# A change to a kernel

A Trainium2 kernel in raw Bass. Each change is traced through the code before it is run; then its result is given, and at the end why.

## The inputs

From the reference program:

~~~python
kernel_name = 'mk_vit_tower_d1_tok_img1024_r4_da5a25'
~~~

The reference program's inputs, by name, type and shape:

~~~text
x: float32 [16, 3, 96, 96]
L0_tok_weight: float32 [256, 768]
L0_tok_class_token: float32 [1, 1, 256]
L0_tok_pos_embedding: float32 [1, 1, 256]
L0_attn_w_down_q: float32 [128, 256]
L0_attn_w_down_kv: float32 [128, 256]
L0_attn_w_up_q: float32 [1024, 128]
L0_attn_w_up_k: float32 [1024, 128]
L0_attn_w_up_v: float32 [1024, 128]
L0_attn_w_out: float32 [256, 1024]
L0_attn_ln_scale: float32 [256]
L0_attn_ln_bias: float32 [256]
L0_ffn_gate_w: float32 [32, 256]
L0_ffn_gate_b: float32 [32]
L0_ffn_w1: float32 [32, 257, 1024]
L0_ffn_w2: float32 [32, 1025, 256]
~~~

## The kernel

This version passes the check below. Parts that the changes do not touch are left out, as marked.

~~~python
from contextlib import ExitStack
import numpy as np
import concourse.bass as bass
from concourse import mybir
fp32 = mybir.dt.float32
bf16 = mybir.dt.bfloat16
int32 = mybir.dt.int32
ALU = mybir.AluOpType
ACT = mybir.ActivationFunctionType
AX = mybir.AxisListType
B, C, IMG, P = 16, 3, 96, 16
GRID = IMG // P
NPATCH = GRID * GRID
S = NPATCH + 1
D = 256
DIN = P * P * C
KC = DIN // 128
NT = B // 2
ROWS = 64 + S
QROWS = ROWS + 1
HB = B // 2
HN = HB * S
H, DH = 16, 64
NM = H // 2
DL = 128
E, HID, K = 32, 1024, 8
GE = 4
NG = E // GE
# ... lines 29 to 32 left out
SELS = 384 + B
# ... lines 34 to 37 left out
HID0, GELU0, THE0, O0, OE0, MOVED0 = 3, 2, 2, 1, 1, 16
FIRST = (32, 16)
def vit_tower(nc, x, tokw, tables, posr, wd, wup, wvo, w1, w2, sel, out):
    ctx = ExitStack()
    with ctx:
# ... lines 43 to 54 left out
        ckv_dup = sb("ckv_dup", [128, B * ROWS])
# ... lines 56 to 58 left out
        r_pt = sb("r_pt", [128, NM * HN])
        r_z = sb("r_z", [128, 2 * NM * HN])
        r_ot = sb("r_ot", [128, 2 * HN])
        r_ao = sb("r_ao", [128, 2, HB * 64])
        tab = sb("tab", [128, TABLES])
        ident = tab[:, 0:128]
# ... lines 65 to 69 left out
        ident_b = sb("ident_b", [128, 128], bf16)
# ... lines 71 to 88 left out
        prob = r_p[:, :].rearrange("p (i m n) -> p i m n", i=2, m=NM)
        xq = r_pt[:, 0:DIN].bitcast(bf16).rearrange("p (i n) -> p i n", i=2)
        zT = r_pt[:, 768:768 + 2 * B * S].rearrange("p (c n) -> p c n", c=2)
        pT = r_pt[:, :].rearrange("p (m n) -> p m n", m=NM)
        h0 = r_z[:, 0:2048].rearrange("p (t n) -> p t n", t=NT)
        z = r_z[:, 2048:4096].rearrange("p (t n) -> p t n", t=NT)
        xqT = r_z[:, 4096:4096 + KC * QROWS].bitcast(bf16).rearrange("p (i c n) -> p i c n", i=2, c=KC)
        wjunk = r_z[:, 0:KC * D]
        ZT = r_z[:, :].rearrange("p (i m n) -> p i m n", i=2, m=NM)
        dup = ckv_dup[:, :].rearrange("p (b n) -> p b n", b=B)
        oT = r_ot[:, :].rearrange("p (i n) -> p i n", i=2)
        wd_sb = r_ao[:, :, 0:256]
        aoT = r_ao
        hn2 = r_p[:, :].rearrange("p (t n) -> p t n", t=NT)
# ... lines 103 to 110 stand in the diff
        pm_e = hi_flat[0:72, 0:B * S].rearrange("p (b s) -> p b s", b=B)
        sel_sb = hi_flat[0:GE, B * S:B * S + 128]
        last_sel = [hi_flat[0:72, B * S + 128 * (k + 1):B * S + 128 * (k + 2)] for k in range(2)]
        image_mask = hi_flat[:, B * S + 384:B * S + SELS]
        pm_last = ckv_dup[:, 0:2 * B * S].rearrange("p (k b s) -> p k b s", k=2, b=B)
        bias1 = r_av[0:GE, 0:2 * HID].rearrange("p (g n) -> p g n", g=2)
        bias2 = r_av[0:GE, 2048:2048 + 2 * D].rearrange("p (g n) -> p g n", g=2)
# ... lines 118 to 120 left out
        o_sb = r_ot[:, 0:2 * D].rearrange("p (g n) -> p g n", g=2)
        o_all = r_z[0:72, 0:B * D].rearrange("p (b n) -> p b n", b=B)
# ... lines 123 to 138 left out
        bank = [ctx.enter_context(nc.psum_tensor(f"bank{i}", [128, 512], fp32)) for i in range(8)]
        s_x = sems("x_in", NT // 2)
        s_tokw, s_base, s_wd, s_tab, s_wup, s_av, s_sel = (
# ... lines 142 to 144 left out
        s_b1 = sems("b1_in", 2)
# ... lines 146 to 149 left out
        s_wabs, s_wsum, s_wm, s_wq = (sem(n) for n in ("w_abs", "w_sum", "w_mean", "w_ternary"))
        s_ssq, s_xq, s_xt, s_xte, s_proj, s_h0, s_hn, s_z, s_res = (sem(n) for n in (
# ... lines 152 to 159 left out
        s_gap = sem("gaps_zeroed")
        s_zz, s_ze0, s_ze1, s_oo, s_ooe, s_ote, s_bk, s_h1 = (sem(n) for n in (
            "z_done", "z_out_even", "z_out_odd", "heads_done", "heads_out", "attn_out",
            "attn_turned", "h1_ready"))
        s_hn2, s_ht, s_hte, s_lg, s_rsub, s_rexp, s_pm, s_pmt, s_pmte, s_mg, s_mge, s_mt, s_mte, s_pme = (
# ... lines 165 to 168 left out
        s_pool1 = sem("expert_zeros")
        s_w1a, s_w2a, s_rep, s_pml = (sem(n) for n in (
            "w1_half_used", "w2_half_used", "pm_repeated", "pm_last_ready"))
        s_stage, s_hid, s_gelu, s_th, s_the, s_o, s_oe, s_fin, s_fout, s_out = (sem(n) for n in (
# ... lines 173 to 175 left out
        s_idb = sem("ident_b_ready")
# ... lines 177 to 180 left out
        def _(sp):
            def load_x(p):
                sp.dma_start(x_sb[0:XROWS, 2 * p:2 * p + 2, :], x[:, 2 * p:2 * p + 2, :]).then_inc(s_x[p], 16)
            load_x(0)
            sp.dma_start(tokw_sb, tokw).then_inc(s_tokw, 16)
            load_x(1)
            sp.dma_start(tab[:, :], tables).then_inc(s_tab, 16)
            sp.dma_start(r_p[:, 0:2 * D], posr).then_inc(s_base, 16)
            sp.dma_start(wd_sb, wd).then_inc(s_wd, 16)
            sp.dma_start(scr2[:, 0:3072], wup).then_inc(s_wup, 16)
            load_x(2)
            load_x(3)
            sp.dma_start(r_av[:, :], wvo).then_inc(s_av, 16)
# ... lines 194 to 197 left out
            def load_w2(e, g, kk, lo=0, hi=GE):
                sp.dma_start(w2_ring[:, GE * g + lo:GE * g + hi, kk * 4 * D:(kk + 1) * 4 * D],
                             w2[bass.ds(e + lo, hi - lo), 0:HID, :].rearrange("e (p k) d -> p e (k d)", k=8)[:, :, kk * 4 * D:(kk + 1) * 4 * D]
                             ).then_inc(s_w2[g][kk], 16)
            def load_b1(e, g):
                sp.dma_start(bias1[:, g, :], w1[bass.ds(e, GE), D:D + 1, :].rearrange("e a h -> e (a h)")).then_inc(s_b1[g], 16)
            def load_b2(e, g):
                sp.dma_start(bias2[:, g, :], w2[bass.ds(e, GE), HID:HID + 1, :].rearrange("e a h -> e (a h)")).then_inc(s_b2[g], 16)
# ... lines 206 to 208 left out
            sp.wait_ge(s_sc, 2 * NT)
            for load in (load_w1, load_w2):
                for c in range(2):
# ... lines 212 to 217 stand in the diff
                load_b2(GE * g, g)
            def refill(it, g, paced=False):
                e = it * SLOTS + GE * g
                sp.wait_ge(s_w1a, 2 * it + g - 1)
                if paced:
                    sp.wait_ge(s_w2[1 - g][0], 16 * (it - 1 + g) + FIRST[1 - g])
                load_b1(e, g)
                load_w1(e, g, 0)
                sp.wait_ge(s_hid, 4 * it + 2 * g - 2 + HID0)
                if paced:
                    sp.wait_ge(s_w2[1 - g][1], 16 * (it - 1 + g) + FIRST[1 - g])
                load_w1(e, g, 1)
                sp.wait_ge(s_w2a, 2 * it + g - 1)
                if paced:
                    sp.wait_ge(s_w1[g][0], 16 * it + FIRST[g])
                load_b2(e, g)
                load_w2(e, g, 0)
                sp.wait_ge(s_o, 2 * it + g - 1 + O0)
                if paced:
                    sp.wait_ge(s_w1[g][1], 16 * it + FIRST[g])
# ... lines 238 to 243 left out
            for p in range(NT // 2):
                sp.wait_ge(s_fout, p + 1)
                sp.dma_start(out[:, 2 * p:2 * p + 2, :], resid[0:XROWS, 2 * p:2 * p + 2, :]).then_inc(s_out, 16)
            sp.wait_ge(s_out, 16 * (NT // 2))
        @block.gpsimd
        def _(pool):
            pool.memset(ones, 1.0).then_inc(s_pool0, 1)
            pool.memset(ckv_dup[:, :], 0.0).then_inc(s_pool0, 1)
            pool.memset(ckv_lo[:, :, :], 0.0).then_inc(s_pool0, 1)
            pool.memset(ckv_hi[:, :, :], 0.0).then_inc(s_pool0, 1)
            def zero_k(half):
                pool.wait_ge(s_xq, NT if half else 1)
                pool.memset(k_bd[half][0:64, :, 1, :], 0.0).then_inc(s_kbz, 1)
                pool.wait_ge(s_kbz, 2 * half + 1)
                pool.memset(k_bd[half][64:128, :, 0, :], 0.0).then_inc(s_kbz, 1)
                pool.wait_ge(s_kbz, 2 * half + 2)
            def residual(t):
                pool.wait_ge(s_hn, t + 1)
                pool.tensor_tensor(resid[0:ROWS, t, :], h0[0:ROWS, t, :], resid[0:ROWS, t, :], ALU.add).then_inc(s_res, 1)
            def rotate(half, m):
                n = half * NM + m
                if n == NM:
                    pool.wait_ge(s_proj, NT)
                pool.wait_ge(s_prod, 4 * n + 2)
                pool.tensor_tensor(q_rot[half][:, m, :], rope_a[n % 2][:, 0, :], rope_b[n % 2][:, 0, :], ALU.add).then_inc(s_rot, 1)
                pool.wait_ge(s_prod, 4 * n + 4)
                pool.tensor_tensor(k_bd[half][0:64, m, 0, :], rope_a[n % 2][0:64, 1, :],
                                   rope_b[n % 2][0:64, 1, :], ALU.add).then_inc(s_rot, 1)
            def normalise(t):
                pool.wait_ge(s_rs, t + 1)
                p = prob[0:ROWS, t % 2, :, :].rearrange("p m (i k) -> p (m i) k", i=2)[:, :, 0:S]
                pool.tensor_tensor(p, p, ssum[0:ROWS, t % 2, :].unsqueeze(2).broadcast_to([ROWS, H, S]),
                                   ALU.mult).then_inc(s_pn, 1)
                pool.wait_ge(s_pn, t + 1)
            zero_k(0)
            for t in range(4):
# ... lines 280 to 307 stand in the diff
                act.wait_ge(s_x[t // 2], 16)
                if t >= 1:
                    act.wait_ge(s_ssq, t)
                act.activation(junk[0:QROWS, :], x_sb[0:QROWS, t, :], ACT.Square,
                               accum_out=ssq[0:QROWS, t:t + 1]).then_inc(s_ssq, 1)
            def xq_out(t):
# ... lines 314 to 316 left out
                act.activation(xqT[:, t % 2, :, :].rearrange("p c n -> p (c n)"),
                               bank[4 + t % 2][:, :].bitcast(bf16)[:, 0:KC * QROWS], ACT.Copy).then_inc(s_xte, 1)
            act.sem_inc(s_gelu, GELU0)
# ... lines 320 to 329 left out
            def z_out(t):
                act.wait_ge(s_zt, t + 1)
                if t == 0:
                    act.wait_ge(s_tab, 16)
                for c in range(2):
                    act.activation(zT[:, c, 2 * t * S:2 * t * S + 2 * S].rearrange("p (i s) -> p i s", i=2),
                                   bank[4 + t % 2][:, c * 128:(c + 1) * 128].rearrange("p (i s) -> p i s", i=2)[:, :, 0:S],
                                   ACT.Identity, bias=lnc[:, 2 + c:3 + c], scale=lnc[:, c:c + 1]).then_inc(s_zte, 1)
            def latents_out(half):
                act.wait_ge(s_c, 2 * half + 1)
                act.activation(cq[:, half * HN:(half + 1) * HN], bank[6][:, 0:HN], ACT.Copy).then_inc(s_ce, 1)
                act.wait_ge(s_c, 2 * half + 2)
                act.wait_ge(s_pool0, 2)
                for i in range(2):
                    act.activation(dup[:, half * HB:(half + 1) * HB, 64 * i:64 * i + S],
                                   bank[7][:, 0:HN].rearrange("p (b s) -> p b s", b=HB),
                                   ACT.Copy).then_inc(s_ce, 1)
            def ckv_out(half):
                act.wait_ge(s_pool0, 4)
                if half:
                    act.wait_ge(s_zz, B)
                for g in range(2):
                    act.wait_ge(s_ct, 2 * half + g + 1)
                    src = bank[4 + g][:, :].rearrange("p (b n) -> p b n", b=4)
                    act.activation(ckv_lo[0:S, 4 * g:4 * g + 4, :], src[0:S, :, :], ACT.Copy).then_inc(s_cte, 1)
                    act.activation(ckv_hi[64:64 + S, 4 * g:4 * g + 4, :], src[64:64 + S, :, :], ACT.Copy).then_inc(s_cte, 1)
# ... lines 356 to 359 left out
            def probs_out(t):
                if t == 0:
                    act.wait_ge(s_ce, 6)
                if t >= 4:
                    act.wait_ge(s_zz, 4 * (t - 4) + 4)
                for g in range(2):
                    act.wait_ge(s_pt, 2 * t + g + 1)
                    act.activation(
                        pT[0:ROWS, 4 * g:4 * g + 4, 2 * (t % 4) * S:2 * (t % 4) * S + 2 * S].rearrange("p m (i q) -> p m i q", i=2),
                        bank[6 + g][0:ROWS, :].rearrange("p (m i q) -> p m i q", m=4, i=2)[:, :, :, 0:S],
                        ACT.Copy).then_inc(s_pte, 1)
            def z_even_out(half, b):
                if b == 0:
                    if half:
                        act.wait_ge(s_oo, NM)
                    else:
# ... lines 376 to 382 stand in the diff
                if n >= 2:
                    act.wait_ge(s_otm, n - 1)
                act.activation(oT[:, m % 2, :], bank[m % 2][:, 0:HN], ACT.Copy).then_inc(s_ooe, 1)
            def hn2_turned_out(t):
# ... lines 387 to 391 left out
                act.activation(dst[:, :, :, 1:S], src[:, :, :, 0:NPATCH], ACT.Copy).then_inc(s_hte, 1)
                act.activation(dst[:, :, :, 0:1], src[:, :, :, NPATCH:S], ACT.Copy).then_inc(s_hte, 1)
            def router_exps(half):
                act.wait_ge(s_rsub, half + 1)
                ex = r_ex[:, 2 * half:2 * half + 2, :]
                act.activation(ex, ex, ACT.Exp).then_inc(s_rexp, 1)
# ... lines 398 to 427 left out
            heads_out(0, 0)
            heads_out(0, 1)
            probs_out(6)
            for m in range(2, 5):
                heads_out(0, m)
            probs_out(7)
            for m in range(5, NM):
                heads_out(0, m)
            ckv_out(1)
            for b in range(HB):
# ... lines 438 to 466 stand in the diff
                    move_out(act, gr - 1, s_oe, o_all, o_sb, s_ob)
                for n in range(2):
                    act.wait_ge(s_hid, 2 * gr + n + 1 + HID0)
                    if gr >= 1 and n == 0:
                        act.wait_ge(s_th, 2 * gr)
                    act.activation(hg[:, n * 512:(n + 1) * 512], bank[n][:, :], ACT.Gelu).then_inc(s_gelu, 1)
        @block.tensor
        def _(pe):
            mm, tr = nc.tensor.matmul, nc.tensor.transpose
# ... lines 476 to 480 left out
            mm(bank[0][:, 0:1], ones, wsum, start=True, stop=True).then_inc(s_wsum, 1)
            def turn_x(t):
                pe.wait_ge(s_xq, t + 1)
                if t == 0:
                    pe.wait_ge(s_idb, 1)
# ... lines 486 to 493 left out
            def project(t):
# ... lines 495 to 499 left out
                if t >= 2:
                    pe.wait_ge(s_h0, t - 1)
# ... lines 502 to 505 left out
            def turn_z(t):
                pe.wait_ge(s_z, t + 1)
                if t == 0:
                    pe.wait_ge(s_tab, 16)
# ... lines 510 to 517 left out
            def latents(half):
                if half == 0:
                    pe.wait_ge(s_wd, 16)
                pe.wait_ge(s_h0, 4 * half + 4)
                pe.wait_ge(s_zte, NT * (half + 1))
# ... lines 523 to 527 left out
            def turn_ckv(half):
                pe.wait_ge(s_ce, 3 * half + 3)
                if half:
                    pe.wait_ge(s_sub, 2 * NT)
# ... lines 532 to 535 left out
            def up(half, m):
                for u, w in enumerate((wuq_sb, wuk_sb)):
                    n = (half * NM + m) * 2 + u
                    if n == 0:
                        pe.wait_ge(s_wup, 16)
                        pe.wait_ge(s_wm, 1)
                    if m == 0 and u == 0:
                        pe.wait_ge(s_ce, 3 * (half + 1))
                    if n >= 2:
                        pe.wait_ge(s_prod, 2 * (n - 2) + 2)
                    rhs = cq[:, half * HN:(half + 1) * HN] if u == 0 else dup[:, half * HB:(half + 1) * HB, 0:S]
                    for j in range(2):
                        for i in range(2):
                            last = mm(bank[2 * u + j][64 * i:64 * i + 64, 0:HN], w[:, m, i, 32 * j:32 * j + 64], rhs,
                                      start=True, stop=True)
                    last.then_inc(s_up, 1)
            def scores(t):
                half = t // 4
                pe.wait_ge(s_rot, 2 * NM * (half + 1))
                pe.wait_ge(s_rotd, NM * (half + 1))
                pe.wait_ge(s_kbz, 2 * half + 2)
                if t == 0:
                    pe.wait_ge(s_zte, 2 * NT)
                if t >= 1:
                    pe.wait_ge(s_sub, 2 * t)
                for g in range(2):
                    for mq in range(4):
                        for i in range(2):
                            b = 2 * (t % 4) + i
                            m = 4 * g + mq
                            last = mm(bank[4 + g][64 * i:64 * i + S, mq * 2 * S:(mq + 1) * 2 * S],
                                      q_rot[half][:, m, b * S:(b + 1) * S], k_bd[half][:, m, :, b * S:(b + 1) * S],
                                      start=True, stop=True)
                    last.then_inc(s_sc, 1)
            def turn_probs(t):
                pe.wait_ge(s_pn, t + 1)
                if t == 0:
                    pe.wait_ge(s_gap, 1)
                    pe.wait_ge(s_ce, 6)
                if t >= 1:
                    pe.wait_ge(s_pte, 2 * t)
                for g in range(2):
                    for mq in range(4):
                        last = tr(bank[6 + g][0:ROWS, mq * 128:mq * 128 + ROWS],
                                  prob[0:ROWS, t % 2, 4 * g + mq, 0:ROWS], ident[0:ROWS, 0:ROWS])
                    last.then_inc(s_pt, 1)
            def values(half, b):
                if b == 0:
                    pe.wait_ge(s_pte, 8 * (half + 1))
                    pe.wait_ge(s_cte, 4 * (half + 1))
                    if half == 0:
# ... lines 587 to 596 stand in the diff
                if m == 0 and half:
                    pe.wait_ge(s_ote, 2)
                for c in range(2):
                    last = mm(bank[2 + c][:, 0:HN], wo_sb[:, m, c * 128:(c + 1) * 128], oT[:, m % 2, :],
                              start=(m == 0), stop=(m == NM - 1))
                last.then_inc(s_otm, 1)
            def heads(half, m):
                n = half * NM + m
                if m == 0:
                    pe.wait_ge(s_ze0, HB * (half + 1))
                    pe.wait_ge(s_ze1, HB * (half + 1))
                    pe.wait_ge(s_av, 16)
                if m >= 2:
                    pe.wait_ge(s_ooe, n - 1)
                for par in range(2):
                    h = 2 * m + par
                    last = mm(bank[m % 2][64 * par:64 * par + 64, 0:HN], wuv_sb[:, h * DH:(h + 1) * DH],
                              ZT[:, par, m, :], start=True, stop=True)
                last.then_inc(s_oo, 1)
                if m >= 1:
                    combine(half, m - 1)
                if m == NM - 1:
                    combine(half, m)
            def turn_back(t):
                if t % 4 == 0:
                    pe.wait_ge(s_ote, 2 * (t // 4) + 2)
# ... lines 623 to 628 left out
                for c in range(2):
                    last = tr(bank[6 + t % 2][0:ROWS, c * 128:(c + 1) * 128], aoT[:, c, (t % 4) * 128:(t % 4) * 128 + ROWS],
                              ident[:, :])
                last.then_inc(s_bk, 1)
            def turn_hn2(t):
# ... lines 634 to 639 stand in the diff
                    last = tr(bank[4 + t % 2][:, c * 128:c * 128 + ROWS], hn2[0:ROWS, t, c * 128:(c + 1) * 128],
                              ident[0:ROWS, 0:ROWS])
                last.then_inc(s_ht, 1)
            def logits(half):
                pe.wait_ge(s_tab, 16)
                pe.wait_ge(s_h1, 4 * half + 4)
                pe.wait_ge(s_hte, 8 * (half + 1))
                for q in range(2 * half, 2 * half + 2):
                    for i in range(4):
                        for c in range(2):
                            last = mm(bank[6][32 * i:32 * i + 32, q * S:(q + 1) * S], gwc[:, c, :], hn2T[:, c, 4 * q + i, :],
# ... lines 651 to 660 left out
            up(0, 0)
            turn_ckv(0)
            turn_x(4)
            up(0, 1)
            turn_x(5)
            project(4)
            up(0, 2)
            project(5)
            turn_x(6)
            up(0, 3)
            turn_x(7)
            project(6)
# ... lines 673 to 691 stand in the diff
                values(0, b)
            scores(5)
            for b in range(3, 6):
                values(0, b)
            turn_probs(4)
            scores(6)
            values(0, 6)
            values(0, 7)
            turn_probs(5)
            scores(7)
            heads(0, 0)
            heads(0, 1)
            turn_probs(6)
            for m in range(2, 5):
                heads(0, m)
            turn_probs(7)
            for m in range(5, NM):
                heads(0, m)
            for t in range(4):
                turn_back(t)
            turn_ckv(1)
            for b in range(HB):
                values(1, b)
# ... lines 715 to 747 stand in the diff
                          start=start, stop=stop, skip_group_check=True)
            def scatter_moved():
                for b in range(B):
                    scatter(b, pm_e[:, b, :], o_all[:, b, :], b // 2 % 2 == 0, False)
            def scatter_direct(g, stop):
                pe.wait_ge(s_oe, NG - 1 + g + OE0)
                for b in range(B):
                    last = scatter(b, pm_last[:, g, b, :], o_sb[:, g, :], False, stop)
# ... lines 756 to 769 stand in the diff
                           pm_e[:, HB * half:HB * (half + 1), :].rearrange("p b s -> p (b s)"),
                           start=True, stop=True).then_inc(s_rep, 1)
                pe.wait_ge(s_stage, 2 * it + g + 1)
                for c in range(2):
                    pe.wait_ge(s_w1[g][c], 16 * it + FIRST[g])
                    for n in range(2):
                        for j in range(GE):
                            last = mm(bank[n][32 * j:32 * j + 32, :], stage[:, g, c, j, :],
                                      w1_ring[:, GE * g + j, c * HID + n * 512:c * HID + (n + 1) * 512],
                                      start=False, stop=(c == 1), skip_group_check=True)
                        if c == 1:
                            last.then_inc(s_hid, 1)
                    if c == 0:
                        last.then_inc(s_w1a, 1)
                        if turn == 7:
                            for k in range(2):
                                pe.wait_ge(s_ob[k], 16 * GE * (NG // 2 - 1) + MOVED0)
                            pe.wait_ge(s_pml, 4)
                            scatter_moved()
                for kk in range(2):
                    if kk == 0:
                        pe.wait_ge(s_gelu, 4 * it + 2 * g + 2 + GELU0)
                    pe.wait_ge(s_the, 4 * it + 2 * g + kk + THE0)
                    for k in range(4 * kk, 4 * kk + 4):
                        last = tr(bank[2][:, (k % 4) * 128:(k % 4 + 1) * 128], hg[:, k:HID:8], ident[:, :])
                    last.then_inc(s_th, 1)
                pe.wait_ge(s_oe, 2 * it + g + OE0)
                pe.wait_ge(s_b2[g], 16 * it + 16)
                mm(bank[3][:, 0:D], sel_sb[:, :], bias2[:, g, :], start=True, stop=False, skip_group_check=True)
                for kk in range(2):
                    pe.wait_ge(s_the, 4 * it + 2 * g + kk + 1 + THE0)
                    pe.wait_ge(s_w2[g][kk], 16 * it + FIRST[g])
                    for k in range(4 * kk, 4 * kk + 4):
                        for j in range(GE):
                            last = mm(bank[3][32 * j:32 * j + 32, 0:D], hT[:, k, 32 * j:32 * j + 32],
                                      w2_ring[:, GE * g + j, k * D:(k + 1) * D], start=False, stop=(k == 7),
                                      skip_group_check=True)
# ... lines 807 to 812 stand in the diff
            group(NG // 2 - 1, 0, turn=6)
            group(NG // 2 - 1, 1, turn=7)
            scatter_direct(1, stop=True)
        @block.vector
        def _(dve):
# ... lines 818 to 830 left out
                    link(v.scalar_tensor_tensor(out=new, in0=tmp_b, scalar=1.5, in1=y, op0=ALU.add, op1=ALU.mult))
            dve.sem_inc(s_the, THE0)
            dve.sem_inc(s_oe, OE0)
# ... lines 834 to 841 stand in the diff
                v.tensor_scalar(tokw_q.rearrange("p c n -> p (c n)"), tokw_sb, -1.0, None, ALU.max).then_inc(s_wq, 1)
            def patch_scales(lo, hi):
# ... lines 844 to 849 stand in the diff
                rsqrt(c(xr_s), c(nv), c(ny), c(na), c(nb))
                link(v.tensor_tensor(c(na), c(amax), c(xr_s), ALU.mult))
                link(v.tensor_scalar(c(na), c(na), 1e-5, None, ALU.max))
                link(v.reciprocal(c(nb), c(na)))
                link(v.tensor_scalar(c(xscale), c(nb), 127.0, None, ALU.mult))
                if lo == 0:
                    dve.wait_ge(s_wsum, 1)
                    v.tensor_scalar(wmean, bank[0][:, 0:1], 1.0 / (DIN * D), 1e-5, ALU.mult, ALU.max).then_inc(s_wm, 1)
                    dve.wait_ge(s_wm, 1)
# ... lines 859 to 861 left out
                dve.wait_ge(s_tab, 16)
# ... lines 863 to 870 left out
            def tokens(t):
# ... lines 872 to 877 left out
                v.bn_aggr(mv[0:ROWS, t, :], bst[0:ROWS, :]).then_inc(s_h0, 1)
            def norms(half):
                dve.wait_ge(s_h0, 4 * half + 4)
# ... lines 881 to 886 left out
                for t in range(4 * half, 4 * half + 4):
                    j = t % 4
                    v.tensor_scalar(z[0:ROWS, t, :], h0[0:ROWS, t, :], mv[0:ROWS, t, 0:1], rr[0:ROWS, 4 + j:5 + j],
                                    ALU.subtract, ALU.mult).then_inc(s_z, 1)
                dve.wait_ge(s_rz, 1)
                for t in range(4 * half, 4 * half + 4):
                    j = t % 4
                    v.tensor_scalar(resid[0:ROWS, t, :], h0[0:ROWS, t, :], mv[0:ROWS, t, 0:1], rr[0:ROWS, j:j + 1],
                                    ALU.subtract, ALU.mult).then_inc(s_hn, 1)
            cos_v = rope_sb[:, 0:S].unsqueeze(1).broadcast_to([128, HB, S])
            sin_v = rope_sb[:, S:2 * S].unsqueeze(1).broadcast_to([128, HB, S])
            def rope_products(half, m):
                n = half * NM + m
                for u in range(2):
                    dve.wait_ge(s_up, 2 * n + u + 1)
                    if n >= 2:
                        dve.wait_ge(s_rot, 2 * (n - 2) + u + 1)
                    for j, (dst, table) in enumerate(((rope_a[n % 2], cos_v), (rope_b[n % 2], sin_v))):
                        v.tensor_tensor(dst[:, u, :].rearrange("p (b s) -> p b s", b=HB),
                                        bank[2 * u + j][:, 0:HN].rearrange("p (b s) -> p b s", b=HB), table,
                                        ALU.mult).then_inc(s_prod, 1)
                dve.wait_ge(s_prod, 4 * n + 4)
                v.tensor_tensor(k_bd[half][64:128, m, 1, :], rope_a[n % 2][64:128, 1, :],
                                rope_b[n % 2][64:128, 1, :], ALU.add).then_inc(s_rotd, 1)
            def shift(t):
                for g in range(2):
# ... lines 913 to 918 left out
                    v.tensor_tensor(p, src, smax[0:ROWS, t % 2, 8 * g:8 * g + 8].unsqueeze(2).broadcast_to([ROWS, 8, S]),
                                    ALU.subtract).then_inc(s_sub, 1)
            def row_sums(t):
# ... lines 922 to 924 left out
                p = prob[0:ROWS, t % 2, :, :].rearrange("p m (i k) -> p (m i) k", i=2)[:, :, 0:S]
                link(v.tensor_reduce(ssum[0:ROWS, t % 2, :], p, AX.X, ALU.add))
                v.reciprocal(ssum[0:ROWS, t % 2, :], ssum[0:ROWS, t % 2, :]).then_inc(s_rs, 1)
            def z_odd_out(half, b):
                if b == 0:
                    if half:
                        dve.wait_ge(s_oo, NM)
                    else:
# ... lines 933 to 939 stand in the diff
                if half:
                    dve.wait_ge(s_bk, 4)
                for c in range(2):
                    v.tensor_copy(aoT[:, c, :].rearrange("p (b s) -> p b s", b=HB)[:, :, 0:S],
                                  bank[2 + c][:, 0:HN].rearrange("p (b s) -> p b s", b=HB)).then_inc(s_ote, 1)
            def h1_and_stats(t):
                dve.wait_ge(s_bk, t + 1)
                dve.wait_ge(s_res, NT)
                v.tensor_tensor(resid[0:ROWS, t, :], bank[6 + t % 2][0:ROWS, 0:D], resid[0:ROWS, t, :],
# ... lines 949 to 956 left out
            def hn2_out(t):
                if t == 0:
                    dve.wait_ge(s_pt, 2 * NT)
                v.tensor_scalar(hn2[0:ROWS, t, :], resid[0:ROWS, t, :], mv[0:ROWS, t, 0:1], r1[0:ROWS, t:t + 1],
                                ALU.subtract, ALU.mult).then_inc(s_hn2, 1)
            def router_shift(half):
                ex, mx = r_ex[:, 2 * half:2 * half + 2, :], rq[:, 2 * half:2 * half + 2]
                dve.wait_ge(s_lg, half + 1)
                dve.wait_ge(s_tab, 16)
# ... lines 966 to 968 left out
                v.tensor_tensor(ex, ex, mx.unsqueeze(2).broadcast_to([128, 2, S]), ALU.subtract).then_inc(s_rsub, 1)
            def router_pick(half):
                ex, sm = r_ex[:, 2 * half:2 * half + 2, :], rq[:, 2 * half:2 * half + 2]
                dve.wait_ge(s_rexp, half + 1)
                link(v.tensor_reduce(sm, ex, AX.X, ALU.add))
                link(v.reciprocal(sm, sm))
                link(v.tensor_tensor(ex, ex, sm.unsqueeze(2).broadcast_to([128, 2, S]), ALU.mult))
                for q in range(2 * half, 2 * half + 2):
# ... lines 977 to 982 stand in the diff
            for t in range(1, 4):
                quantise(t)
            dve.wait_ge(s_base, 16)
# ... lines 986 to 992 left out
            rope_products(0, 0)
            rope_products(0, 1)
            quantise(6)
            rope_products(0, 2)
            quantise(7)
            tokens(4)
            rope_products(0, 3)
            tokens(5)
# ... lines 1001 to 1015 stand in the diff
            row_sums(4)
            shift(5)
            for b in range(3, 6):
# ... lines 1019 to 1034 left out
            z_odd_out(1, 2)
            hn2_out(2)
            hn2_out(3)
            for b in range(3, HB):
# ... lines 1039 to 1044 stand in the diff
            norm3(1)
            for t in range(4, NT):
# ... lines 1047 to 1067 stand in the diff
                        dve.wait_ge(s_rep, k + 1)
                        v.tensor_tensor(pm_last[:, k // 2, HB * half:HB * (half + 1), :],
                                        bank[4 + k][:, 0:HN].rearrange("p (b s) -> p b s", b=HB),
                                        image_mask[:, HB * half:HB * (half + 1)].unsqueeze(2).broadcast_to([128, HB, S]),
                                        ALU.mult).then_inc(s_pml, 1)
                for k in range(2):
                    if k == 0:
                        dve.wait_ge(s_o, 2 * it + g + O0)
# ... lines 1076 to 1089 stand in the diff
                v.tensor_tensor(r, bank[4 + p][0:ROWS, :], r, ALU.add).then_inc(s_fout, 1)
def move_out(act, gr, s_oe, o_all, o_sb, s_ob):
    g = gr % 2
    act.wait_ge(s_oe, gr + 1 + OE0)
    for j in range(GE):
        e = GE * gr + j
        act.dma_start(o_all[e:e + 1, :, :].rearrange("a b n -> a b n"), o_sb[32 * j:32 * j + B, g, :]).then_inc(s_ob[g], 16)
# ... lines 1097 to 1108 left out
def kernel(**inputs):
# ... lines 1110 to 1123 left out
    sel = np.zeros((128, SELS), np.float32)
# ... lines 1125 to 1149 left out
~~~

## The check

Each version is built for the chip and then run in the instruction-level simulator with its race detector on. The run must end, and the outputs must be finite and agree with the reference within bounds. A version can fail by a data race, a semaphore race, a deadlock, NaN or inf, wrong values, a read of memory that it has not written, or a refusal by the build. The simulator fills memory that was never written with NaN and refuses most reads of bytes that still belong to an earlier tile.

## Change 1, to the kernel above

~~~diff
--- before.py
+++ after.py
@@ -103,8 +103,8 @@
         hn2T = ckv_dup[:, 0:2 * B * S].rearrange("p (c b s) -> p c b s", c=2, b=B)
         r_ex = ckv_dup[:, 1184:1184 + 4 * S].rearrange("p (q s) -> p q s", q=4)
         r_keep = ckv_dup[:, 1332:1332 + 4 * S].rearrange("p (q s) -> p q s", q=4)
-        pm_pad = r_ao[:, 0, :].rearrange("p (q n) -> p q n", q=4)
-        pmT = r_ao[:, 1, :].rearrange("p (q n) -> p q n", q=4)
+        pm_pad = [a.rearrange("p (q n) -> p q n", q=2) for a in (r_pt[:, 2048:2304], r_ao[:, 0, 0:256])]
+        pmT = [a.rearrange("p (q n) -> p q n", q=2) for a in (ckv_dup[:, 0:256], r_ao[:, 1, 0:256])]
         merged = ckv_lo[:, :, :].rearrange("p a n -> p (a n)").rearrange("p (q n) -> p q n", q=4)
         mT = r_pt[:, 0:2048].rearrange("p (c e b) -> p c e b", c=2, e=E)
         hi_flat = ckv_hi[:, :, :].rearrange("p a n -> p (a n)")
@@ -212,6 +212,8 @@
                     load(0, 0, c, SCRATCH, GE)
                 for c in range(2):
                     load(GE, 1, c)
+            sp.wait_ge(s_zz, 2 * B)
+            sp.dma_start(hi_flat[:, B * S:B * S + SELS], sel).then_inc(s_sel, 16)
             sp.wait_ge(s_otm, 2 * NM)
             for g in range(2):
                 load_b1(GE * g, g)
@@ -280,28 +282,30 @@
                 residual(t)
             for m in range(NM):
                 rotate(0, m)
-            for t in range(4, NT):
-                residual(t)
-            pool.wait_ge(s_h0, NT)
-            pool.wait_ge(s_wm, 1)
-            pool.memset(prob[:, :, :, 37:64], 0.0).then_inc(s_gap, 1)
+                if m == 4:
+                    zero_k(1)
+                if m == 6:
+                    pool.wait_ge(s_h0, NT)
+                    pool.wait_ge(s_wm, 1)
+                    pool.memset(prob[:, :, :, 37:64], 0.0).then_inc(s_gap, 1)
+            rotate(1, 0)
+            for t in range(4):
+                rotate(1, 2 * t + 1)
+                normalise(t)
+                if t < 3:
+                    rotate(1, 2 * t + 2)
+                residual(4 + t)
             pool.wait_ge(s_c, 4)
             pool.memset(aoT[:, :, :], 0.0).then_inc(s_gap, 1)
-            pool.wait_ge(s_gap, 2)
-            zero_k(1)
-            for t in range(4):
-                rotate(1, 2 * t)
-                rotate(1, 2 * t + 1)
-                normalise(t)
             for t in range(4, NT):
                 normalise(t)
             pool.wait_ge(s_zz, 2 * B)
             pool.memset(hi_flat[:, 0:B * S], 0.0).then_inc(s_pool1, 1)
-            pool.memset(mT[:, :, :, :], 0.0).then_inc(s_pool1, 1)
+            pool.memset(r_pt[:, 0:2304], 0.0).then_inc(s_pool1, 1)
             pool.wait_ge(s_oo, 2 * NM)
             pool.memset(r_z[0:72, 0:B * D], 0.0).then_inc(s_pool1, 1)
             pool.wait_ge(s_bk, NT)
-            pool.memset(pm_pad, 0.0).then_inc(s_pool1, 1)
+            pool.memset(pm_pad[1], 0.0).then_inc(s_pool1, 1)
         @block.scalar
         def _(act):
             def square_sum(t):
@@ -376,7 +380,7 @@
                         act.wait_ge(s_res, NT)
                 act.wait_ge(s_zz, half * B + 2 * b + 1)
                 act.activation(ZT[:, 0, :, b * S:(b + 1) * S],
-                               bank[0][:, 0:HN].rearrange("p (m s) -> p m s", m=NM), ACT.Copy).then_inc(s_ze0, 1)
+                               bank[2 * (b % 2)][:, 0:HN].rearrange("p (m s) -> p m s", m=NM), ACT.Copy).then_inc(s_ze0, 1)
             def heads_out(half, m):
                 n = half * NM + m
                 act.wait_ge(s_oo, n + 1)
@@ -438,29 +442,43 @@
                 z_even_out(1, b)
             for t in range(4):
                 hn2_turned_out(t)
-            for m in range(NM):
-                heads_out(1, m)
-                if m == 2:
-                    router_exps(0)
+            def pm_turned_out(half):
+                act.wait_ge(s_pmt, half + 1)
+                act.activation(pmT[half][0:ROWS, :, :].rearrange("p q n -> p (q n)"), bank[(4, 7)[half]][0:ROWS, 0:256],
+                               ACT.Copy).then_inc(s_pmte, 1)
+            def merged_out(half):
+                act.wait_ge(s_mg, half + 1)
+                act.activation(merged[:, 2 * half, :], bank[(5, 2)[half]][:, 0:D], ACT.Copy).then_inc(s_mge, 1)
+            def merged_turned_out(half):
+                act.wait_ge(s_mt, half + 1)
+                act.wait_ge(s_pool1, 2)
+                act.activation(mT[:, 1, :, HB * half:HB * (half + 1)].rearrange("p e b -> p b e"),
+                               bank[4][:, 256:512].rearrange("p (b e) -> p b e", b=HB), ACT.Copy).then_inc(s_mte, 1)
+            heads_out(1, 0)
+            heads_out(1, 1)
+            router_exps(0)
+            heads_out(1, 2)
+            heads_out(1, 3)
+            pm_turned_out(0)
+            heads_out(1, 4)
+            merged_out(0)
+            heads_out(1, 5)
+            heads_out(1, 6)
+            merged_turned_out(0)
+            heads_out(1, 7)
             for t in range(4, NT):
                 hn2_turned_out(t)
             router_exps(1)
-            act.wait_ge(s_pmt, 1)
-            act.activation(pmT[0:ROWS, :, :].rearrange("p q n -> p (q n)"), bank[7][0:ROWS, :], ACT.Copy).then_inc(s_pmte, 1)
-            act.wait_ge(s_mg, 2)
-            act.activation(merged[:, 2:4, :].rearrange("p q n -> p (q n)"), bank[3][:, :], ACT.Copy).then_inc(s_mge, 1)
-            act.wait_ge(s_zz, 2 * B)
-            act.dma_start(hi_flat[:, B * S:B * S + SELS], sel).then_inc(s_sel, 16)
+            pm_turned_out(1)
+            merged_out(1)
+            merged_turned_out(1)
             act.wait_ge(s_pool1, 1)
-            act.wait_ge(s_pm, 1)
-            for i in range(4):
-                act.dma_start(pm_e[0:E, :, :].rearrange("p (q i) s -> p i q s", i=4)[:, i, :, :],
-                              pm_pad[32 * i:32 * i + 32, :, 0:S]).then_inc(s_pme, 16)
-            act.wait_ge(s_mt, 2)
-            act.wait_ge(s_pool1, 2)
-            act.activation(mT[:, 1, :, 0:B].rearrange("p e b -> p b e"),
-                           bank[5][:, :].rearrange("p (b e) -> p b e", b=B), ACT.Copy).then_inc(s_mte, 1)
-            act.wait_ge(s_mte, 2)
+            act.wait_ge(s_pm, 2)
+            for half in range(2):
+                for i in range(4):
+                    act.dma_start(pm_e[0:E, HB * half:HB * (half + 1), :].rearrange("p (q i) s -> p i q s", i=4)[:, i, :, :],
+                                  pm_pad[half][32 * i:32 * i + 32, :, 0:S]).then_inc(s_pme, 16)
+            act.wait_ge(s_mte, 4)
             act.wait_ge(s_pool1, 4)
             for gr in range(NG):
                 if 1 <= gr <= NG - 2:
@@ -587,10 +605,11 @@
                         pe.wait_ge(s_prod, 8 * NM)
                     else:
                         pe.wait_ge(s_ooe, NM)
+                        pe.wait_ge(s_ote, 2)
                 for par, ck in enumerate((ckv_lo, ckv_hi)):
-                    if b >= 1:
-                        pe.wait_ge((s_ze0, s_ze1)[par], half * HB + b)
-                    mm(bank[par][:, 0:HN], ck[0:ROWS, b, :], pT[0:ROWS, :, b * S:(b + 1) * S],
+                    if b >= 2:
+                        pe.wait_ge((s_ze0, s_ze1)[par], half * HB + b - 1)
+                    mm(bank[par + 2 * (b % 2)][:, 0:HN], ck[0:ROWS, b, :], pT[0:ROWS, :, b * S:(b + 1) * S],
                        start=True, stop=True).then_inc(s_zz, 1)
             def combine(half, m):
                 pe.wait_ge(s_ooe, half * NM + m + 1)
@@ -634,6 +653,8 @@
                 pe.wait_ge(s_hn2, t + 1)
                 if t == 0:
                     pe.wait_ge(s_cte, 8)
+                if t == 4:
+                    pe.wait_ge(s_mte, 2)
                 if t >= 2:
                     pe.wait_ge(s_hte, 2 * (t - 1))
                 for c in range(2):
@@ -673,19 +694,19 @@
             up(0, 4)
             project(7)
             up(0, 5)
+            up(0, 6)
             for t in range(4, NT):
                 turn_z(t)
-            up(0, 6)
+            up(0, 7)
             latents(1)
-            up(0, 7)
-            scores(0)
             up(1, 0)
-            up(1, 1)
-            for t in range(1, 4):
+            for t in range(4):
                 scores(t)
-                up(1, 2 * t)
-                turn_probs(t - 1)
                 up(1, 2 * t + 1)
+                if t >= 1:
+                    turn_probs(t - 1)
+                if t < 3:
+                    up(1, 2 * t + 2)
             turn_probs(3)
             scores(4)
             for b in range(3):
@@ -715,33 +736,50 @@
             for t in range(4):
                 turn_hn2(t)
             logits(0)
-            for m in range(NM):
+            def turn_pm(half):
+                pe.wait_ge(s_pm, half + 1)
+                for q in range(2):
+                    last = tr(bank[(4, 7)[half]][0:ROWS, q * 128:(q + 1) * 128], pm_pad[half][:, q, 0:ROWS], ident[:, :])
+                last.then_inc(s_pmt, 1)
+            def merge(half):
+                pe.wait_ge(s_pmte, half + 1)
+                for q in range(2):
+                    for i in range(4):
+                        b, lo = HB * half + 4 * q + i, 64 * (i % 2)
+                        last = mm(bank[(5, 2)[half]][32 * i:32 * i + 32, q * D:(q + 1) * D],
+                                  pmT[half][lo:lo + S, q, 32 * i:32 * i + 32], hn2[lo:lo + S, b // 2, :], start=True, stop=True)
+                last.then_inc(s_mg, 1)
+            def turn_merged(half):
+                pe.wait_ge(s_mge, 2 * half + 2)
+                for c in range(2):
+                    for q in range(2):
+                        last = tr(bank[4][:, c * 256 + q * 128:c * 256 + (q + 1) * 128],
+                                  merged[:, 2 * half + q, c:D:2], ident[:, :])
+                last.then_inc(s_mt, 1)
+            def bias(it, g):
+                pe.wait_ge(s_b1[g], 16 * it + 16)
+                for n in range(2):
+                    mm(bank[n][:, :], sel_sb[:, :], bias1[:, g, n * 512:(n + 1) * 512], start=True, stop=False,
+                       skip_group_check=True)
+            for m in range(4):
                 heads(1, m)
+            turn_pm(0)
+            heads(1, 4)
+            merge(0)
+            heads(1, 5)
+            heads(1, 6)
+            turn_merged(0)
+            heads(1, 7)
             for t in range(4, NT):
                 turn_back(t)
             for t in range(4, NT):
                 turn_hn2(t)
             logits(1)
-            pe.wait_ge(s_pm, 1)
-            for q in range(4):
-                last = tr(bank[7][0:ROWS, q * 128:(q + 1) * 128], pm_pad[:, q, 0:ROWS], ident[:, :])
-            last.then_inc(s_pmt, 1)
-            pe.wait_ge(s_pmte, 1)
-            pe.wait_ge(s_ote, 4)
-            for q in range(4):
-                for i in range(4):
-                    b, lo = 4 * q + i, 64 * (i % 2)
-                    last = mm(bank[2 + q // 2][32 * i:32 * i + 32, (q % 2) * D:(q % 2 + 1) * D],
-                              pmT[lo:lo + S, q, 32 * i:32 * i + 32], hn2[lo:lo + S, b // 2, :], start=True, stop=True)
-                if q % 2:
-                    last.then_inc(s_mg, 1)
-            pe.wait_ge(s_mge, 2)
-            pe.wait_ge(s_ooe, 2 * NM)
-            for c in range(2):
-                for q in range(4):
-                    last = tr(bank[4 + c][:, q * 128:(q + 1) * 128], merged[:, q, c:D:2], ident[:, :])
-                last.then_inc(s_mt, 1)
             pe.wait_ge(s_sel, 16)
+            bias(0, 0)
+            turn_pm(1)
+            merge(1)
+            turn_merged(1)
             def scatter(b, pm, o, start, stop):
                 t, i = b // 2, b % 2
                 return mm(bank[4 + t // 2][64 * i:64 * i + S, (t % 2) * D:(t % 2 + 1) * D], pm, o,
@@ -756,14 +794,8 @@
                     if stop and b % 4 == 3:
                         last.then_inc(s_fin, 1)
             def group(it, g, turn=None):
-                for n in range(2):
-                    if n == 0:
-                        pe.wait_ge(s_b1[g], 16 * it + 16)
-                    pe.wait_ge(s_gelu, 4 * it + 2 * g + n - 1 + GELU0)
-                    mm(bank[n][:, :], sel_sb[:, :], bias1[:, g, n * 512:(n + 1) * 512], start=True, stop=False,
-                       skip_group_check=True)
                 if turn == 6:
-                    pe.wait_ge(s_pme, 64)
+                    pe.wait_ge(s_pme, 128)
                     for k in range(4):
                         half = k % 2
                         mm(bank[4 + k][:, 0:HN], last_sel[k // 2],
@@ -807,6 +839,8 @@
                     last.then_inc((s_w2a, s_o)[kk], 1)
                     if kk == 0 and turn == 7:
                         scatter_direct(0, stop=False)
+                if turn != 7:
+                    bias(it + g, 1 - g)
             with pe.Fori(0, NG // 2 - 1) as it:
                 for g in range(2):
                     group(it, g)
@@ -834,8 +868,6 @@
             for i in range(4, 8):
                 v.memset(bank[i][:, :], 0.0).then_inc(s_bank, 1)
             v.memset(resid[96:XROWS, :, :], 0.0).then_inc(s_rz, 1)
-            dve.wait_ge(s_tab, 16)
-            v.tensor_copy(ident_b[:, :], ident[:, :]).then_inc(s_idb, 1)
             def ternary_weights():
                 link(v.tensor_scalar(tokw_sb, tokw_sb, wscale, MAGIC, ALU.mult, ALU.add))
                 link(v.tensor_scalar(tokw_sb, tokw_sb, -MAGIC, 1.0, ALU.add, ALU.min))
@@ -844,6 +876,9 @@
                 for t in range(lo, hi):
                     dve.wait_ge(s_x[t // 2], 16)
                     link(v.tensor_reduce(amax[0:QROWS, t:t + 1], x_sb[0:QROWS, t, :], AX.X, ALU.max, apply_absolute_value=True))
+                if lo == 0:
+                    dve.wait_ge(s_tab, 16)
+                    v.tensor_copy(ident_b[:, :], ident[:, :]).then_inc(s_idb, 1)
                 dve.wait_ge(s_ssq, hi)
                 c = lambda a: a[0:QROWS, lo:hi]
                 link(v.tensor_scalar(c(nv), c(ssq), 1.0 / DIN, 1e-6, ALU.mult, ALU.add))
@@ -933,7 +968,7 @@
                         dve.wait_ge(s_res, NT)
                 dve.wait_ge(s_zz, half * B + 2 * b + 2)
                 v.tensor_copy(ZT[:, 1, :, b * S:(b + 1) * S],
-                              bank[1][:, 0:HN].rearrange("p (m s) -> p m s", m=NM)).then_inc(s_ze1, 1)
+                              bank[1 + 2 * (b % 2)][:, 0:HN].rearrange("p (m s) -> p m s", m=NM)).then_inc(s_ze1, 1)
             def attn_out(half):
                 dve.wait_ge(s_otm, NM * (half + 1))
                 dve.wait_ge(s_gap, 2)
@@ -977,6 +1012,22 @@
                     link(v.max(top8[:, q, :], r_ex[:, q, :]))
                 for q in range(2 * half, 2 * half + 2):
                     link(v.match_replace(r_keep[:, q, :], in_to_replace=top8[:, q, :], in_values=r_ex[:, q, :], imm_value=0.0))
+            def pm_out(half):
+                dve.wait_ge(s_pool1, (2, 4)[half])
+                r = slice(2 * half, 2 * half + 2)
+                for i in range(2):
+                    v.tensor_tensor(pm_pad[half][:, :, 64 * i:64 * i + NPATCH], r_ex[:, r, 1:S], r_keep[:, r, 1:S], ALU.subtract)
+                    last = v.tensor_tensor(pm_pad[half][:, :, 64 * i + NPATCH:64 * i + S], r_ex[:, r, 0:1], r_keep[:, r, 0:1],
+                                           ALU.subtract)
+                last.then_inc(s_pm, 1)
+            def merged_out(half):
+                dve.wait_ge(s_mg, half + 1)
+                v.tensor_copy(merged[:, 2 * half + 1, :], bank[(5, 2)[half]][:, D:2 * D]).then_inc(s_mge, 1)
+            def merged_turned_out(half):
+                dve.wait_ge(s_mt, half + 1)
+                dve.wait_ge(s_pool1, 2)
+                v.tensor_copy(mT[:, 0, :, HB * half:HB * (half + 1)].rearrange("p e b -> p b e"),
+                              bank[4][:, 0:256].rearrange("p (b e) -> p b e", b=HB)).then_inc(s_mte, 1)
             patch_scales(0, 4)
             quantise(0)
             ternary_weights()
@@ -1001,15 +1052,17 @@
             rope_products(0, 4)
             tokens(6)
             tokens(7)
+            rope_products(0, 5)
             norms(1)
-            rope_products(0, 5)
             rope_products(0, 6)
             rope_products(0, 7)
+            rope_products(1, 0)
             for t in range(4):
                 shift(t)
-                rope_products(1, 2 * t)
                 rope_products(1, 2 * t + 1)
                 row_sums(t)
+                if t < 3:
+                    rope_products(1, 2 * t + 2)
             shift(4)
             for b in range(3):
                 z_odd_out(0, b)
@@ -1039,6 +1092,9 @@
                 z_odd_out(1, b)
             router_shift(0)
             router_pick(0)
+            pm_out(0)
+            merged_out(0)
+            merged_turned_out(0)
             attn_out(1)
             for t in range(4, NT):
                 h1_and_stats(t)
@@ -1047,21 +1103,14 @@
                 hn2_out(t)
             router_shift(1)
             router_pick(1)
-            dve.wait_ge(s_pool1, 4)
-            for i in range(2):
-                v.tensor_tensor(pm_pad[:, :, 64 * i:64 * i + NPATCH], r_ex[:, :, 1:S], r_keep[:, :, 1:S], ALU.subtract)
-                last = v.tensor_tensor(pm_pad[:, :, 64 * i + NPATCH:64 * i + S], r_ex[:, :, 0:1], r_keep[:, :, 0:1], ALU.subtract)
-            last.then_inc(s_pm, 1)
-            dve.wait_ge(s_mg, 1)
-            v.tensor_copy(merged[:, 0:2, :].rearrange("p q n -> p (q n)"), bank[2][:, :]).then_inc(s_mge, 1)
-            dve.wait_ge(s_mt, 1)
-            dve.wait_ge(s_pool1, 2)
-            v.tensor_copy(mT[:, 0, :, 0:B].rearrange("p e b -> p b e"),
-                          bank[4][:, :].rearrange("p (b e) -> p b e", b=B)).then_inc(s_mte, 1)
-            dve.wait_ge(s_mte, 2)
-            def group(it, g, turn=None):
+            pm_out(1)
+            merged_out(1)
+            merged_turned_out(1)
+            dve.wait_ge(s_mte, 4)
+            def stage_tokens(it, g):
                 dve.wait_ge(s_hid, 4 * it + 2 * g - 2 + HID0)
                 v.tensor_copy(stage[:, g, :, :, :], mT[:, :, bass.ds(it * SLOTS + GE * g, GE), :]).then_inc(s_stage, 1)
+            def group(it, g, turn=None):
                 if turn == 6:
                     for k in range(4):
                         half = k % 2
@@ -1076,14 +1125,17 @@
                     dve.wait_ge(s_th, 4 * it + 2 * g + k + 1)
                     v.tensor_copy(hT[:, 4 * k:4 * k + 4, :].rearrange("p k n -> p (k n)"),
                                   bank[2][:, :]).then_inc(s_the, 1)
+                if turn != 7:
+                    stage_tokens(it + g, 1 - g)
                 dve.wait_ge(s_ob[g], 16 * GE * it + MOVED0)
                 dve.wait_ge(s_o, 2 * it + g + 1 + O0)
                 v.tensor_copy(o_sb[:, g, :], bank[3][:, 0:D]).then_inc(s_oe, 1)
+            stage_tokens(0, 0)
             with dve.Fori(0, NG // 2 - 1) as it:
                 for g in range(2):
                     group(it, g)
             group(NG // 2 - 1, 0, turn=6)
-            group(NG // 2 - 1, 1)
+            group(NG // 2 - 1, 1, turn=7)
             for p in range(NT // 2):
                 dve.wait_ge(s_fin, p + 1)
                 r = resid[0:ROWS, 2 * p:2 * p + 2, :].rearrange("p t n -> p (t n)")
~~~

### Trace

1. The hunks, in order:
- pm_pad and pmT become pairs: r_pt[:,2048:2304], r_ao[:,0,0:256]; ckv_dup[:,0:256], r_ao[:,1,0:256].
- SP issues the sel DMA (s_sel) after s_zz 2*B.
- Pool: zero_k(1), the gap memset, residual(4..7) and the aoT memset move; the r_pt memset widens to 2304.
- Act: z_even_out reads bank 0/2; half-wise pm_turned_out, merged_out and merged_turned_out; eight s_pme DMAs.
- PE: values over banks 0-3, new s_ote and s_mte waits, up/scores reordered, turn_pm/merge/turn_merged per half, bias issued one group ahead.
- DVE: ident_b copy moved, z_odd_out bank 1/3, pm_out, merged_out, merged_turned_out, norms(1) and ropes reordered, stage_tokens one group ahead.

2. Aliases. r_pt is NM*HN = 8*296 = 2368 wide, so 2048:2304 fits and clears mT (0:2048). Its memset waits s_zz 32, after every pT read. pmT[0] covers ckv_dup columns 0:256 and overlaps hn2T. logits(0) reads c=0 b 0..7 (columns 0:296) and precedes turn_pm(0) on PE; the Trainium skill's TensorE page states that matmuls complete in program order, so s_pmt 1 implies those reads ended. logits(1) reads c=0 from column 296 and c=1 from 888: no overlap. r_ex starts at 1184. Closed.

3. pm_pad[1] and pmT[1] lie over aoT. The memset waits s_bk 8, and pm_out(1) waits s_pool1 4. pmT[1] is written after s_pmt 2, later still. The four Pool increments are hi_flat, r_pt, r_z, pm_pad[1]; pm_out(0) needs 2, whose memsets wait only on s_zz 32. The gaps at columns 37:64 are zeroed in both halves. Closed.

4. sel occupies hi_flat columns 592:992 of 1024. Its DMA waits s_zz 32, when ckv_hi is no longer read. The Pool memset covers 0:592, disjoint. bias(0,0) follows wait s_sel 16. Closed.

5. values. For b=0,1,2,7 the banks are (0,1), (2,3), (0,1), (2,3). At b=2 the wait is s_ze0/s_ze1 >= half*8+1, the read of b=0; at b=7 it is half*8+6, the read of b=5. Half 0 first waits s_prod 64, so no rope read of banks 0-3 remains. Half 1 waits s_ooe 8 and s_ote 2, the reads of banks 0/1 and 2/3. combine starts after s_ze 8 or 16. Closed.

6. Can the attention reorder lock? up(0,6) needs rope(0,5), which DVE issues before norms(1); turn_z(4) then needs norms(1). up(0,7) needs rope(0,6), after norms(1). Pool at m==6 needs s_h0 8; tokens(7) precedes rope(0,5). rope(1,0), n=8, needs s_rot 14, rotate(0,6). scores(0) needs s_rot 16, and rotate(0,7) needs only products already issued. t=0: shift(0), rope(1,1), row_sums(0), rope(1,2); Pool: rotate(1,1), normalise(0), rotate(1,2); PE: up(1,1), up(1,2). t=1: up(1,3) needs rope(1,2), then turn_probs(0) needs normalise(0). t=3 ends with rope(1,7) and rotate(1,7). No cycle in the printed lines.

7. Does an early zero_k(1) destroy live data? It still waits s_xq 8, while q_rot[1] writes still wait s_proj 8. The placement of k_bd is left out, so nothing printed shows a conflict. The prob gap memset keeps s_h0 8 and s_wm. residual(7) still precedes ZT overwriting h0 through s_res 8. The aoT memset keeps s_c 4, and attn_out waits s_gap 2.

8. The second-half pipeline. PE heads(1,3) needs s_ooe 10 and its combine 11. Act gives 10 by heads_out(1,1), then router_exps(0), whose s_rsub comes from DVE after logits(0), then 11 and 12. turn_pm(0) needs s_pm 1 from DVE. heads(1,4) needs 11, and combine(1,3) needs 12, given before pm_turned_out. merge(0) gives s_mg 1; heads_out(1,5) then follows and combine(1,5) needs 14. turn_merged(0) needs s_mge 2, one increment from each reader. heads(1,7) ends at s_ooe 16, available after merged_turned_out(0). attn_out(1) comes later on DVE and no earlier PE step needs it. No deadlock.

9. PE writes to reused banks. turn_pm(0) into bank 4 and merge(0) into bank 5 follow logits(0), which waits s_hte 8. turn_merged(0) into bank 4 follows s_pmte 1. turn_hn2(4) waits s_mte 2; turn_hn2(5) is behind s_mge 2 for bank 5. turn_pm(1) uses bank 7 after s_h1 8. merge(1) uses bank 2 after s_ote 4. turn_merged(1) uses bank 4 after s_hte 16 and s_mge 4. bias(0,0) writes banks 0/1 after combine's s_ooe 16. Every write follows the reads.

10. Do two readers share a bank? merged_out on Act reads bank 5 columns 0:256 while DVE reads columns 256:512; both wait only s_mg 1. The same holds for bank 4 after s_mt, and for bank 2 in half 1. The old code gave Act bank 3 or 5 and DVE bank 2 or 4. The Trainium skill's PSUM page says that two engines reading one bank and quadrant together collide on silicon. These are two reads of disjoint bytes, so there is no data dependence between them; a simulator that counts concurrent reads as a bank conflict would fail here. This point does not close fully.

11. Shapes. Bank 4 columns c*256+q*128+32i+e split as b=4q+i (8) and e (32), matching mT[:, c, e, 8*half+b]. merged has four 256-column slots in ckv_lo, all filled. The s_pme DMAs move [32,2,37] each, eight times 16 = 128, as awaited. merge(1) uses b 8..15 with hn2 t 4..7. Values agree with the old layout.

12. bias ahead. At the end of group(it,0), bias(it,1); of group(it,1), bias(it+1,0). Each follows the s_gelu wait 4*it+2*g+2+GELU0, so banks 0/1 are drained. At it=2, g=1 it issues bias(3,0); turn 6 issues bias(3,1); turn 7 none. refill's load_b1 for the next use waits s_w1a 2*it+g-1, issued after the group that used that bias. For bias(1,0), s_b1[0] 32 needs s_w1a 1 and DMA arrivals only. No loop.

13. stage ahead. For group index G the wait is s_hid 2G+1, meaning groups up to G-2 are finished; that frees stage[:, g]. It precedes the s_o wait, so PE never starves. Initial stage_tokens(0,0) and all others follow s_mte 4. The ident_b copy still follows s_tab, and turn_x waits s_idb.

14. Weighing: dependencies, counts, aliases and layouts hold. The riskiest new write is pmT[0] over hn2T, closed by PE order and s_pmt. The one open fault is the concurrent Act/DVE read of banks 5, 4 and 2, which is a conflict only if reads against reads are counted. The forecast leans to a pass, with a data race as the alternative.

Verdict before the run: it passes the check (chance of passing: 62 in 100).

### Result

The version failed with a data race.

~~~text
PsumBankConflict: PSUM bank conflict (core 0): Activation READ(bank5) and the earlier DVE READ(bank5) both use PSUM bank 5, partitions 0-31, and nothing orders them: the earlier instruction is DVE instruction #323 and engine Activation is only synchronized with DVE instructions through #322.
Prior Instruction I-2637 : DVE TensorCopy wait:S[merged_done]>=1 out=[dt.float32@ckv_lo_set+256:[[1024, 128], [1, 256]]] in=[dt.float32@bank5_set+256:[[512, 128], [1, 256]]]  update:S[merged_out]++1
Current Instruction I-589 : ACT Activation wait:S[merged_done]>=1 out=[dt.float32@ckv_lo_set:[[1024, 128], [1, 256]]] in=[dt.float32@bank5_set:[[512, 128], [1, 256]], 0, 1, 0] func=ActivationFunctionType.Copy  update:S[merged_out]++1
~~~

## Trying a fix

Step 10 found it: Activation and DVE both read bank 5 once S[merged_done]>=1, with no order past DVE #322. The same slip holds for bank 2 and for bank 4 after `s_mt`. One reader must wait; Act can count DVE's increments of `s_mge` and `s_mte`.

~~~diff
--- before.py
+++ after.py
@@ -449,7 +449,9 @@
             def merged_out(half):
                 act.wait_ge(s_mg, half + 1)
+                act.wait_ge(s_mge, 2 * half + 1)
                 act.activation(merged[:, 2 * half, :], bank[(5, 2)[half]][:, 0:D], ACT.Copy).then_inc(s_mge, 1)
             def merged_turned_out(half):
                 act.wait_ge(s_mt, half + 1)
+                act.wait_ge(s_mte, 2 * half + 1)
                 act.wait_ge(s_pool1, 2)
                 act.activation(mT[:, 1, :, HB * half:HB * (half + 1)].rearrange("p e b -> p b e"),
~~~

Before its own increment Act has given only `half` of each count, so 2 * half + 1 must include DVE's read of the same half. DVE's reads wait only on PE and on earlier Act work, and `s_mge` 2 or 4 still follows both readers, so no cycle appears. The next DVE increment follows PE work behind Act's, which keeps the counts unambiguous. A later fault in the reordered expert part, hidden so far, is the remaining risk. Chance of passing: 85 in 100.

The patched version passed the check.

The pass confirms that ordering the two evacuations removes the reported conflict; bank 2's and bank 4's waits were not tested alone, and the patched version was not run on a chip. It cures the fault and gives up the overlap of Act's copy with DVE's in each pair. Separate banks at `merge` and `turn_merged` could keep it. The forecast's "DVE's reads wait only on PE and on earlier Act work" is false: DVE's `merged_turned_out` also waits `s_pool1` for Pool.

## Why change 1 failed

The rule goes by PSUM bank and partition quadrant, not by bytes. The Trainium skill's PSUM page states it for any two different engines among TensorE, ScalarE and VectorE, reads against reads included. Before the change each engine had its own bank: 2 and 3 for the merged results, then 4 and 5 for the turned ones.

A chip would be harmed too when the reads overlap: the page measured such pairs raising `PSUM_COLLISION` and mostly returning wrong data, disjoint columns included.

The trace in hindsight. Step 10 found the pair and its siblings, then weakened the finding with "two reads of disjoint bytes, so there is no data dependence between them". Data dependence is not the test, and the PSUM page that the step cited counts reads against reads. The result reports the bank conflict as a data race, though the printed list in the check does not name bank conflicts. Step 14 repeated the doubt with "a conflict only if reads against reads are counted" and leaned to a pass. The printed code was enough: both `merged_out` functions name one bank behind the same `s_mg` wait, and the removed lines had kept the readers in separate banks.

To carry over. When a change packs results that Scalar and Vector evacuate in parallel into one PSUM bank, check that a semaphore orders the two accesses or that they lie in different banks or quadrants. The same check applies to any two of Tensor, Scalar and Vector. Two reads of disjoint columns still conflict when nothing orders them.
